# A change to a kernel

A Trainium2 kernel in raw Bass. Each change is traced through the code before it is run; then its result is given, and at the end why.

## The inputs

From the reference program:

~~~python
kernel_name = 'mk_adaln_attn_ffn_d2_seqx_r8_8de148'
~~~

The reference program's inputs, by name, type and shape:

~~~text
x: float32 [16, 128, 128]
cond_1024: float32 [16, 128]
L0_attn_key: float32 [256, 2, 128]
L0_attn_value: float32 [256, 2, 128]
L0_attn_in_proj_weight: float32 [384, 128]
L0_attn_out_weight: float32 [128, 128]
L0_cond2_weight_matrix: float32 [256, 128]
L0_cond2_W_proj: float32 [128, 128]
L0_cond2_b_proj: float32 [128]
L0_ffn_W_fc: float32 [512, 128]
L0_ffn_b_fc: float32 [512]
L0_ffn_A_fc: float32 [16, 128]
L0_ffn_B_fc: float32 [512, 16]
L0_ffn_W_proj: float32 [128, 512]
L0_ffn_b_proj: float32 [128]
L0_ffn_A_proj: float32 [16, 512]
L0_ffn_B_proj: float32 [128, 16]
L1_cond_Wx: float32 [128, 128]
L1_cond_Wh: float32 [128, 128]
L1_cond_b: float32 [128]
L1_attn_w_a: float32 [128, 128]
L1_attn_w_x: float32 [128, 128]
L1_attn_w_out: float32 [128, 64]
L1_attn_mat_v_real: float32 [64, 64]
L1_attn_mat_v_imag: float32 [64, 64]
L1_attn_last_hidden_real: float32 [64]
L1_attn_last_hidden_imag: float32 [64]
L1_cond2_Wxz: float32 [128, 128]
L1_cond2_bxz: float32 [128]
L1_cond2_Whz: float32 [128, 128]
L1_cond2_bhz: float32 [128]
L1_cond2_Wxr: float32 [128, 128]
L1_cond2_bxr: float32 [128]
L1_cond2_Whr: float32 [128, 128]
L1_cond2_bhr: float32 [128]
L1_cond2_Wxh: float32 [128, 128]
L1_cond2_bxh: float32 [128]
L1_cond2_Whh: float32 [128, 128]
L1_cond2_bhh: float32 [128]
L1_cond2_Whq: float32 [128, 128]
L1_cond2_bhq: float32 [128]
L1_ffn_Win: float32 [128, 64]
L1_ffn_bin_: float32 [64]
L1_ffn_W1: float32 [64, 16]
L1_ffn_b1: float32 [64, 16]
L1_ffn_W2: float32 [64, 16]
L1_ffn_b2: float32 [64]
L1_ffn_Wout: float32 [64, 128]
L1_ffn_bout: float32 [128]
~~~

## The kernel

This version passes the check below. Parts that the changes do not touch are left out, as marked.

~~~python
from contextlib import ExitStack
import numpy as np
import concourse.bass as bass
import concourse.mybir as mybir
F32 = mybir.dt.float32
F16 = mybir.dt.float16
BF16 = mybir.dt.bfloat16
I32 = mybir.dt.int32
ACT = mybir.ActivationFunctionType
ALU = mybir.AluOpType
AX = mybir.AxisListType
B, T, D = 16, 128, 128
TOK = B * T
NH, HD = 16, 8
F = 512
FB = F // 128
R = 16
NI = 64
NK = 8
CT = 8
CH = CT * B
NCH = T // CT
TILE = 512
NT = TOK // TILE
HB = B // 2
NEWTON_PER_CHUNK = 3
RSQRT_MAGIC = float(0x5f3759df)
RSQRT_STEPS = 3
QMAX = 127.0
ROUND = 12582912.0
def bc(ap, axis, n):
    v = ap.unsqueeze(axis)
    return v.to_broadcast(list(v.shape[:axis]) + [n] + list(v.shape[axis + 1:]))
def build(nc, d, out):
    with ExitStack() as ctx:
        def sb(name, shape, dt=F32):
            return ctx.enter_context(nc.sbuf_tensor(name, shape, dt))
        def sem(name):
            return ctx.enter_context(nc.semaphore(name))
        psum = ctx.enter_context(nc.psum_tensor("psum", [128, 8, 512], F32))
        bank = [psum[:, i, :] for i in range(8)]
        x_all = sb("x_all", [128, TOK])
        cond = sb("cond", [128, B])
        w_qkv = sb("w_qkv", [128, 3, 128])
        w_o = sb("w_o", [128, 128])
        ident = sb("ident", [128, 128])
        ones = sb("ones", [128, 128])
        kmask = sb("kmask", [128, 8])
        vmask = sb("vmask", [128, 8])
        rep_f = sb("rep_f", [128, CT, 128])
        rep = sb("rep", [128, CT, 128], BF16)
        c2_w = sb("c2_w", [128, 3, 128])
        c2_b = sb("c2_b", [128, 1])
        w_ff = sb("w_ff", [128, 2, F])
        a_ff = sb("a_ff", [R, 128 + F])
        b_ff = sb("b_ff", [R, F + 128])
        bias_ff = sb("bias_ff", [128, FB + 1])
# ... lines 58 to 62 left out
        a_t = sb("a_t", [128, 128])
        a_n = sb("a_n", [128, 128])
# ... lines 65 to 73 left out
        w2 = sb("w2", [128, NK])
        b2 = sb("b2", [64, 1])
        w_y = sb("w_y", [128, 128])
# ... lines 77 to 92 stand in the diff
        psumr = sb("psumr", [128, NH])
        prec = sb("prec", [128, NH])
        pt_par = sb("pt_par", [128, 2, 2, CH])
        attn = sb("attn", [128, NH, HD])
        attn_t = sb("attn_t", [128, CH])
        xx = sb("xx", [128, 2, 128])
        dd = sb("dd", [128, 128])
        two_i = sb("two_i", [128, 128])
        fro = sb("fro", [128, 4])
        wabs = sb("wabs", [128, 2, F])
        wq = sb("wq", [128, 2, F])
        wq2 = sb("wq2", [128, 2, F])
        wmax = sb("wmax", [128, 2])
        wrow = sb("wrow", [2, 128])
        wtop = sb("wtop", [2, 1])
        wdiag = sb("wdiag", [2, 2])
        wscale = sb("wscale", [128, 2])
        wrem = sb("wrem", [128, 3, 2])
        winv = sb("winv", [128, 2])
        w_eff = sb("w_eff", [128, 2, F])
        u_c2 = sb("u_c2", [128, B])
        u_pr = sb("u_pr", [128, B])
# ... lines 115 to 121 left out
        c_hi = sb("c_hi", [128, B], F16)
        c_lo = sb("c_lo", [128, B], F16)
# ... lines 124 to 156 left out
        hg = sb("hg", [128, 2, CT, B])
        hg_hi = sb("hg_hi", [128, B], F16)
        hg_lo = sb("hg_lo", [128, B], F16)
        y_g = sb("y_g", [128, 2 * CH])
        s_ff = sb("s_ff", [128, 2 * CH])
# ... lines 162 to 172 stand in the diff
             "s_psub", "s_exp", "s_psum", "s_prec", "s_pt", "s_ptb", "s_pv", "s_att", "s_attt", "s_attc", "s_o",
             "s_res"))
        (n_t, n_d, n_x, n_ev) = (sem(n) for n in ("n_t", "n_d", "n_x", "n_ev"))
        (f_lg, f_lgc, f_fc, f_ge, f_pr, f_x) = (sem(n) for n in ("f_lg", "f_lgc", "f_fc", "f_ge", "f_pr", "f_x"))
        (split_w, split_b, split_c, r_mm, r_h16, r_h, r_low) = (
            sem(n) for n in ("split_w", "split_b", "split_c", "r_mm", "r_h16", "r_h", "r_low"))
        (a_mm, a_cp, a_sq, a_mag, a_y, a_yy, a_myy, a_den, a_inv, a_root, a_fac, a_a4, a_xc, a_roll, a_xn, u_mm, u_cp, s_init, s_m, s_red, s_s,
         y_mm, x_1, v_inv, v_out) = (sem(n) for n in (
             "a_mm", "a_cp", "a_sq", "a_mag", "a_y", "a_yy", "a_myy", "a_den", "a_inv", "a_root", "a_fac", "a_a4", "a_xc", "a_roll", "a_xn",
             "u_mm", "u_cp", "s_init", "s_m", "s_red", "s_s", "y_mm", "x_1", "v_inv", "v_out"))
        (g_rmm, g_zmm, g_cmm, g_rs, g_zs, g_oz, g_hs, g_rh16, g_rh, g_rlo, g_zhs, g_ps, g_h16, g_h, g_hlo) = (
            sem(n) for n in ("g_rmm", "g_zmm", "g_cmm", "g_rs", "g_zs", "g_oz", "g_hs", "g_rh16", "g_rh", "g_rlo",
                             "g_zhs", "g_ps", "g_h16", "g_h", "g_hlo"))
        (y_pe, y_cp, i_mm, i_cp, q_re, q_mm, q_x, w2_set, o_mm, g_mm, g_cp, stored) = (sem(n) for n in (
            "y_pe", "y_cp", "i_mm", "i_cp", "q_re", "q_mm", "q_x", "w2_set", "o_mm", "g_mm", "g_cp", "stored"))
# ... lines 188 to 202 stand in the diff
                             (w_out2[:, :], "w_out2"), (v_ri[:, :, :], "v_ri"), (h0_ri[:, :], "h0_ri"),
                             (w_gx[:, :, :], "w_gx"), (b_in4[:, :, :], "b_in4"), (w_q[:, :], "w_q"),
                             (b_q[:, :], "b_q"), (w_in[:, :], "w_in"), (b_in[:, :], "b_in"), (w1[:, :], "w1"),
                             (b1[:, :], "b1"), (w2[:, :], "w2"), (b2[:, :], "b2"), (w_y[:, :], "w_y"),
                             (b_y[:, :], "b_y")):
                sp.dma_start(dst, d[src]).then_inc(ld_l1, 16)
            with sp.Fori(0, NCH // 2) as p:
                sp.wait_ge(q_x, p + 1)
# ... lines 211 to 217 stand in the diff
            pool.memset(q_par[:, :, :, :], 0.0).then_inc(zeros_set, 1)
            pool.memset(pt_par[:, :, :, :], 0.0).then_inc(zeros_set, 1)
            pool.memset(vinv_r[:, :], 0.0).then_inc(zeros_set, 1)
            pool.memset(g_out[:, :, :, :], 0.0).then_inc(zeros_set, 1)
            pool.memset(vinv_i[:, :], 0.0).then_inc(zeros_set, 1)
            pool.memset(s_end[:, :, :], 0.0).then_inc(zeros_set, 1)
            pool.wait_ge(ld_att, ATT_LOADS)
            pool.tensor_copy(rep[:, :, :], rep_f[:, :, :]).then_inc(rep_set, 1)
            pool.wait_ge(ld_rec, 16)
# ... lines 227 to 232 stand in the diff
                if i:
                    pool.wait_ge(w2_set, 1)
                pool.tensor_tensor(w2_d[half, :, :], bc(ident[half, half], 1, NK), bc(w2[half, :], 2, 64),
                                   ALU.mult).then_inc(w2_set, 1)
# ... lines 237 to 240 left out
            pool.tensor_tensor(b_r1[:, :, :], b_in4[:, :, :], b_s[:, 0, :, :], ALU.subtract).then_inc(split_b, 1)
# ... lines 242 to 244 left out
            pool.tensor_tensor(b_s[:, 2, :, :], b_r1[:, :, :], b_s[:, 1, :, :], ALU.subtract).then_inc(split_b, 1)
        ZEROS = 7
        FFN_AT = ({0: (1,), 1: (2,), 2: (3, 4), 3: (5, 6), 4: (7,)}, {5: (0,)})
        RELU_AT = ({0: (5,), 1: (6,), 3: (7,)}, {4: (0,), 5: (1, 2), 6: (3, 4)})
        def gate(w, par):
# ... lines 250 to 281 stand in the diff
            def newton_x(n):
# ... lines 283 to 351 stand in the diff
                    pe.wait_ge(f_lgc, t - 1)
                pe.matmul(bank[t % 2][:, :], c2_w[:, 2, :], x_all[:, TILE * t:TILE * t + TILE],
                          start=True, stop=True).then_inc(f_lg, 1)
                pe.wait_ge(f_lgc, t + 1)
                for k in range(FB):
                    if t >= 1:
                        pe.wait_ge(f_ge, FB * (t - 1) + k + 1)
                    pe.matmul(bank[2 + k][:, :], w_eff[:, 0, 128 * k:128 * k + 128], logits[:, t % 2, :],
# ... lines 360 to 362 left out
                for k in range(FB):
                    pe.wait_ge(f_ge, FB * t + k + 1)
                    mm = pe.matmul(bank[6][:, :], w_eff[:, 1, 128 * k:128 * k + 128], g_ff[:, t % 2, k, :],
                                   start=(k == 0), stop=(k == FB - 1))
# ... lines 367 to 369 left out
            for k in range(2):
                mm = pe.matmul(bank[7][:, 128 * k:128 * k + 128], v_ri[:, k, :], w_out2[0:64, :],
# ... lines 372 to 378 left out
            def bias(ps, w, first):
# ... lines 380 to 422 left out
            def tick(k, par, rnn, front, scan, gru, y_, ffn, pair):
                c1, c2, c3, c4 = k - 1, k - 2, k - 3, k - 4
                odd = 1 - par
                for j in range(CT):
# ... lines 427 to 494 left out
                    if front and j == 7:
                        pe.wait_ge(a_xn, c1 + 1)
                        pe.matmul(bank[4][:, 256:384], vinv_i[:, :], xc[:, odd, 0:2, 0:CT, :],
                                  start=False, stop=True).then_inc(u_mm, 1)
                    if j == 7 and rnn is True and not (isinstance(k, int) and k == NCH - 1):
                        pe.wait_ge(r_h16, CT * k + CT)
                        rnn_in(k + 1, odd)
            pe.wait_ge(v_inv, 4)
            rnn_in(0, 0)
# ... lines 504 to 540 stand in the diff
                    if t >= 2 and k == 0:
                        act.wait_ge(f_pr, t - 1)
                    act.activation(g_ff[:, t % 2, k, :], bank[2 + k][:, :], ACT.Gelu,
                                   bias=bias_ff[:, k:k + 1]).then_inc(f_ge, 1)
            act.wait_ge(ld_l1, L1_LOADS)
# ... lines 546 to 549 left out
            def tick(k, par, rnn, front, scan, gru, y_, ffn, pair):
                c1, c2, c3, c4 = k - 1, k - 2, k - 3, k - 4
                odd = 1 - par
                for j in range(CT):
                    cols = slice(B * j, B * j + B)
                    if gru:
# ... lines 556 to 560 left out
                        act.activation(g_omz[:, :], gate(1, odd)[:, cols], ACT.Sigmoid,
                                       scale=-1.0).then_inc(g_oz, 1)
# ... lines 563 to 568 left out
                    if ffn and par == 0 and j == 5:
                        act.wait_ge(g_mm, pair + 1)
                        act.activation(g_s[:, :], bank[7][0:64, 0:2 * CH], ACT.Identity,
                                       bias=b2[:, 0:1]).then_inc(g_cp, 1)
                    if front and j in (4, 5, 6):
                        square_step(c1, j - 4)
                    if front and j == 7:
# ... lines 576 to 582 left out
                        act.activation(xc[:, odd, 0, 1:CT + 1, :], xc[:, odd, 2, 1:CT + 1, :], ACT.Copy,
                                       scale=-1.0).then_inc(a_xn, 1)
# ... lines 585 to 592 left out
                    if y_ and j == 2:
                        act.wait_ge(y_pe, c4 + 1)
                        act.activation(y_g[:, CH * par:CH * par + CH], bank[6][:, CH * par:CH * par + CH],
                                       ACT.Identity, bias=b_q[:, 0:1]).then_inc(y_cp, 1)
                    if front and j == 7:
                        act.wait_ge(u_mm, c1 + 1)
                        u = bank[4][:, 256:384].rearrange("p (c n) -> p n c", c=2)
                        act.activation(u_first[:, :, :], u[:, 0:HB, :], ACT.Copy)
                        act.activation(m3[:, 0:NI - HB, :, 2], u[:, HB:NI, :], ACT.Copy).then_inc(u_cp, 1)
                    if ffn and par == 1 and j == 4:
                        act.wait_ge(i_mm, pair + 1)
                        act.activation(s_ff[:, :], bank[7][:, 256:512], ACT.Identity,
                                       bias=b_in[:, 0:1]).then_inc(i_cp, 1)
                        act.wait_ge(i_cp, pair + 1)
                    if ffn:
                        for kk in RELU_AT[par].get(j, ()):
                            act.activation(relu[:, kk, :], s_ff[:, :], ACT.Relu, bias=b1[:, kk:kk + 1],
                                           scale=w1[:, kk:kk + 1]).then_inc(q_re, 1)
# ... lines 611 to 657 stand in the diff
            dve.scalar_tensor_tensor(wrem[:, 1, :], wrem[:, 0, :], -QMAX - 1, top, ALU.mult, ALU.add).then_inc(s_div, 1)
            dve.wait_ge(s_div, 2)
# ... lines 660 to 695 stand in the diff
                                         ALU.mult, ALU.add).then_inc(n_d, 1)
# ... lines 697 to 758 stand in the diff
                    dve.wait_ge(f_fc, FB * (t - 1))
                dve.tensor_tensor(by_b(logits[:, t % 2, :]), by_b(bank[t % 2][:, :]), bc(u_pr[:, :], 1, TILE // B),
                                  ALU.add).then_inc(f_lgc, 1)
                dve.wait_ge(f_pr, t + 1)
                xt = x_all[:, TILE * t:TILE * t + TILE]
                dve.scalar_tensor_tensor(xt, bank[6][:, :], bias_ff[:, FB:FB + 1], xt,
                                         ALU.add, ALU.add).then_inc(f_x, 1)
            dve.wait_ge(zeros_set, ZEROS)
            dve.wait_ge(n_ev, NEWTON_PER_CHUNK * NCH)
            dve.tensor_copy(vinv_r[0:64, 0:64], xx[0:64, 1, 0:64]).then_inc(v_inv, 1)
            dve.tensor_copy(vinv_r[64:128, 64:128], xx[64:128, 1, 64:128]).then_inc(v_inv, 1)
            dve.tensor_copy(vinv_i[0:64, 0:64], xx[0:64, 1, 64:128]).then_inc(v_inv, 1)
            dve.tensor_scalar(vinv_i[64:128, 64:128], xx[64:128, 1, 0:64], -1.0, None, ALU.mult).then_inc(v_inv, 1)
            dve.wait_ge(ld_l1, L1_LOADS)
# ... lines 773 to 835 left out
            def tick(k, par, rnn, front, scan, gru, y_, ffn, pair):
                c1, c2, c3, c4 = k - 1, k - 2, k - 3, k - 4
                odd = 1 - par
                for j in range(CT):
# ... lines 840 to 883 left out
                    if scan and j == 5:
                        dve.wait_ge(y_mm, c2 + 1)
                        x1 = x_all[:, bass.ds(c2 * CH, CH)]
                        dve.tensor_tensor(x1, bank[6][:, 0:CH], x1, ALU.add).then_inc(x_1, 1)
                    if front and j in (4, 5, 6):
                        rsqrt_y(c1, j - 4)
                    if front and j == 4:
                        a_inverse(c1)
                    if front and j == 6:
                        scan_inputs(c1, odd)
                    if front and j == 7:
                        a_quads(c1)
                    if ffn and par == 0 and j == 6:
                        dve.wait_ge(q_mm, pair + 1)
                        at = bass.ds(pair * 2 * CH, 2 * CH)
# ... lines 899 to 904 stand in the diff
             5 <= k <= NCH + 4, (k - 5) // 2)
    for k in range(5):
        one(k)
    with eng.Fori(0, NCH // 2 - 3) as i:
        tick(2 * i + 5, 1, True, True, True, True, True, True, i)
        tick(2 * i + 6, 0, True, True, True, True, True, True, i)
    for k in range(NCH - 1, NCH + 5):
        one(k)
# ... lines 913 to 969 left out
~~~

## The check

Each version is built for the chip and then run in the instruction-level simulator with its race detector on. The run must end, and the outputs must be finite and agree with the reference within bounds. A version can fail by a data race, a semaphore race, a deadlock, NaN or inf, wrong values, a read of memory that it has not written, or a refusal by the build. The simulator fills memory that was never written with NaN and refuses most reads of bytes that still belong to an earlier tile.

## Change 1, to the kernel above

~~~diff
--- before.py
+++ after.py
@@ -77,16 +77,16 @@
         b_y = sb("b_y", [128, 1])
         prod = sb("prod", [128, NT, TILE])
         wts = sb("wts", [128, TOK])
-        smax = sb("smax", [128, TILE // B])
-        ssum = sb("ssum", [128, TILE // B])
-        srec = sb("srec", [128, TILE // B])
+        smax = sb("smax", [128, NT, TILE // B])
+        ssum = sb("ssum", [128, NT, TILE // B])
+        srec = sb("srec", [128, NT, TILE // B])
         qin = sb("qin", [128, 2, CH])
         q_par = sb("q_par", [128, 2, 2, CH])
         kbd = sb("kbd", [128, 2, CT, 8, 16])
         v_s = sb("v_s", [128, 2, 3, 128], BF16)
         v_r1 = sb("v_r1", [128, 128])
         v_r2 = sb("v_r2", [128, 128])
-        vbd = sb("vbd", [128, CT * 2, 8, 8])
+        vbd = sb("vbd", [128, 2, CT * 2, 8, 8])
         pmax = sb("pmax", [128, NH])
         pshift = sb("pshift", [128, NH, 16])
         probs = sb("probs", [128, NH, 16])
@@ -162,11 +162,16 @@
         relu = sb("relu", [128, NK, 2 * CH])
         w2_d = sb("w2_d", [128, NK, 64])
         g_s = sb("g_s", [64, 2 * CH])
-        ld_x, ld_att, ld_ff, ld_v, ld_rec, ld_l1 = (sem(n) for n in ("ld_x", "ld_att", "ld_ff", "ld_v", "ld_rec", "ld_l1"))
+        ld_w, ld_u, ld_att, ld_ff, ld_v, ld_rec, ld_l1 = (
+            sem(n) for n in ("ld_w", "ld_u", "ld_att", "ld_ff", "ld_v", "ld_rec", "ld_l1"))
+        ld_x = [sem("ld_x" + str(t)) for t in range(NT)]
         zeros_set, rep_set, q_setup, h0_set, s_div = (sem(n) for n in ("zeros_set", "rep_set", "q_setup", "h0_set", "s_div"))
         (c_prod, c_sum, c_max, c_sub, c_exp, c_tot, c_rec, c_wts) = (
             sem(n) for n in ("c_prod", "c_sum", "c_max", "c_sub", "c_exp", "c_tot", "c_rec", "c_wts"))
-        (w_dve, w_pe, w_act) = (sem(n) for n in ("setup_dve", "setup_pe", "setup_act"))
+        (w_abs, w_max, w_row, w_top, w_diag, w_spread, w_scale, w_quot, w_err, w_lora, w_effs) = (sem(n) for n in (
+            "w_abs", "w_max", "w_row", "w_top", "w_diag", "w_spread", "w_scale", "w_quot", "w_err", "w_lora", "w_effs"))
+        (u_1, u_g, u_2, u_w, n_sq, n_fro, n_neg, n_sum, n_rec, n_x0) = (sem(n) for n in (
+            "u_1", "u_g", "u_2", "u_w", "n_sq", "n_fro", "n_neg", "n_sum", "n_rec", "n_x0"))
         (s_qin, s_qkv, s_qpar, s_kbd, s_v1, s_v2, s_vs, s_vrep, s_vbd, s_sc, s_pmax, s_psub, s_exp, s_psum, s_prec,
          s_pt, s_ptb, s_pv, s_att, s_attt, s_attc, s_o, s_res) = (sem(n) for n in (
              "s_qin", "s_qkv", "s_qpar", "s_kbd", "s_v1", "s_v2", "s_vs", "s_vrep", "s_vbd", "s_sc", "s_pmax",
@@ -188,15 +193,15 @@
         block = ctx.enter_context(nc.Block())
         @block.sync
         def _(sp):
-            sp.dma_start(x_all[:, :], d["x"]).then_inc(ld_x, 16)
-            sp.dma_start(cond[:, :], d["cond"]).then_inc(ld_x, 16)
-            for dst, src in ((w_qkv[:, :, :], "w_qkv"), (w_o[:, :], "w_o"), (ident[:, :], "ident"),
+            sp.dma_start(w_ff[:, :, :], d["w_ff"]).then_inc(ld_w, 16)
+            sp.dma_start(ident[:, :], d["ident"]).then_inc(ld_w, 16)
+            for t in range(NT):
+                at = slice(TILE * t, TILE * t + TILE)
+                sp.dma_start(x_all[:, at], d["x"][:, at]).then_inc(ld_x[t], 16)
+            for dst, src in ((w_qkv[:, :, :], "w_qkv"), (w_o[:, :], "w_o"),
                              (kmask[:, :], "kmask"), (vmask[:, :], "vmask"), (rep_f[:, :, :], "rep")):
                 sp.dma_start(dst, d[src]).then_inc(ld_att, 16)
-            for dst, src in ((a_t[:, :], "a_t"), (a_n[:, :], "a_n")):
-                sp.dma_start(dst, d[src]).then_inc(ld_v, 16)
-            for dst, src in ((w_ff[:, :, :], "w_ff"), (a_ff[:, :], "a_ff"), (b_ff[:, :], "b_ff"),
-                             (bias_ff[:, :], "bias_ff"), (c2_w[:, :, :], "c2_w"), (c2_b[:, :], "c2_b")):
+            for dst, src in ((a_ff[:, :], "a_ff"), (b_ff[:, :], "b_ff"), (bias_ff[:, :], "bias_ff")):
                 sp.dma_start(dst, d[src]).then_inc(ld_ff, 16)
             sp.dma_start(w_rec[:, :, :], d["w_rec"]).then_inc(ld_rec, 16)
             for dst, src in ((w_rnn[:, :], "w_rnn"), (w_ax[:, :, :], "w_ax"),
@@ -211,7 +216,7 @@
                 sp.dma_start(out[:, bass.ds(p * 2 * CH, 2 * CH)],
                              x_all[:, bass.ds(p * 2 * CH, 2 * CH)]).then_inc(stored, 16)
             sp.wait_ge(stored, 16 * (NCH // 2))
-        ATT_LOADS, FF_LOADS, V_LOADS, L1_LOADS = 16 * 6, 16 * 6, 16 * 2, 16 * 17
+        W_LOADS, U_LOADS, ATT_LOADS, FF_LOADS, V_LOADS, L1_LOADS = 16 * 2, 16 * 3, 16 * 5, 16 * 3, 16 * 2, 16 * 17
         @block.gpsimd
         def _(pool):
             pool.memset(ones[:, :], 1.0).then_inc(zeros_set, 1)
@@ -227,6 +232,7 @@
             pool.tensor_copy(w_hi[:, :, :], w_rec[:, :, :]).then_inc(split_w, 1)
             pool.wait_ge(split_w, 1)
             pool.tensor_tensor(w_lo[:, :, :], w_rec[:, :, :], w_hi[:, :, :], ALU.subtract).then_inc(split_w, 1)
+            pool.wait_ge(ld_w, W_LOADS)
             pool.wait_ge(ld_l1, L1_LOADS)
             pool.wait_ge(split_w, 2)
             for i, half in enumerate((slice(0, 64), slice(64, 128))):
@@ -250,32 +256,32 @@
             return bank[2 * par + w % 2][:, CH * (w // 2):CH * (w // 2) + CH]
         @block.tensor
         def _(pe):
-            pe.wait_ge(zeros_set, ZEROS)
-            pe.wait_ge(w_dve, 2)
-            pe.matmul(bank[7][:, 0:1], ones[:, :], fro[:, 0:1], start=True, stop=True).then_inc(w_pe, 1)
+            pe.wait_ge(zeros_set, 1)
+            pe.wait_ge(ld_w, W_LOADS)
+            pe.wait_ge(w_max, 1)
+            pe.matmul(bank[6][0:2, 0:128], wmax[:, :], ident[:, :], start=True, stop=True).then_inc(w_row, 1)
+            pe.wait_ge(w_diag, 1)
+            pe.matmul(bank[6][:, 128:130], ones[0:2, :], wdiag[:, :], start=True, stop=True).then_inc(w_spread, 1)
+            pe.wait_ge(ld_u, U_LOADS)
+            pe.matmul(bank[5][:, 0:B], c2_w[:, 0, :], cond[:, :], start=True, stop=True).then_inc(u_1, 1)
+            pe.wait_ge(u_g, 1)
+            pe.matmul(bank[5][:, B:2 * B], c2_w[:, 1, :], u_c2[:, :], start=True, stop=True).then_inc(u_2, 1)
+            pe.wait_ge(n_fro, 1)
+            pe.matmul(bank[7][:, 0:1], ones[:, :], fro[:, 0:1], start=True, stop=True).then_inc(n_sum, 1)
             for t in range(NT):
                 pe.wait_ge(c_prod, t + 1)
-                if t >= 2:
-                    pe.wait_ge(c_sub, t - 1)
-                pe.matmul(bank[t % 2][:, :], ones[:, :], prod[:, t, :], start=True, stop=True).then_inc(c_sum, 1)
-            pe.wait_ge(ld_att, ATT_LOADS)
-            pe.wait_ge(w_dve, 7)
-            pe.matmul(bank[6][0:2, 0:128], wmax[:, :], ident[:, :], start=True, stop=True).then_inc(w_pe, 1)
-            pe.wait_ge(w_dve, 9)
-            pe.matmul(bank[6][:, 128:130], ones[0:2, :], wdiag[:, :], start=True, stop=True).then_inc(w_pe, 1)
-            pe.wait_ge(ld_ff, FF_LOADS)
-            pe.matmul(bank[4][:, :], a_ff[:, 0:128], b_ff[:, 0:F], start=True, stop=True).then_inc(w_pe, 1)
-            for k in range(FB):
-                mm = pe.matmul(bank[5][:, 128 * k:128 * k + 128], a_ff[:, 128 + 128 * k:256 + 128 * k],
-                               b_ff[:, F:F + 128], start=True, stop=True)
-            mm.then_inc(w_pe, 1)
-            pe.matmul(bank[3][:, 0:B], c2_w[:, 0, :], cond[:, :], start=True, stop=True).then_inc(w_pe, 1)
-            pe.wait_ge(w_act, 1)
-            pe.matmul(bank[3][:, 16:16 + B], c2_w[:, 1, :], u_c2[:, :], start=True, stop=True).then_inc(w_pe, 1)
-            pe.wait_ge(w_dve, 17)
+                pe.matmul(bank[t][:, :], ones[:, :], prod[:, t, :], start=True, stop=True).then_inc(c_sum, 1)
+            def low_rank():
+                pe.wait_ge(ld_ff, FF_LOADS)
+                pe.wait_ge(c_sub, 2)
+                pe.matmul(bank[0][:, :], a_ff[:, 0:128], b_ff[:, 0:F], start=True, stop=True)
+                for k in range(FB):
+                    mm = pe.matmul(bank[1][:, 128 * k:128 * k + 128], a_ff[:, 128 + 128 * k:256 + 128 * k],
+                                   b_ff[:, F:F + 128], start=True, stop=True)
+                mm.then_inc(w_lora, 1)
             def newton_t(n):
                 if isinstance(n, int) and n == 0:
-                    pe.wait_ge(w_dve, 6)
+                    pe.wait_ge(n_x0, 1)
                 else:
                     pe.wait_ge(n_ev, n)
                 pe.matmul(bank[7][:, 0:128], a_t[:, :], xx[:, 0, :], start=True, stop=True).then_inc(n_t, 1)
@@ -283,69 +289,86 @@
                 pe.wait_ge(n_d, n + 1)
                 pe.matmul(bank[7][:, 128:256], xx[:, 1, :], dd[:, :], start=True, stop=True)
                 pe.matmul(bank[7][:, 256:384], dd[:, :], xx[:, 1, :], start=True, stop=True).then_inc(n_x, 1)
-            def qkv(c, par, first):
+            def qkv(c, par):
                 pe.wait_ge(s_qin, c + 1)
-                if not first:
+                if not (isinstance(c, int) and c == 0):
+                    pe.wait_ge(s_kbd, c)
                     pe.wait_ge(s_vs, c)
                 pe.matmul(bank[4][:, 0:128], w_qkv[:, 0, :], qin[:, par, :], start=True, stop=True)
                 pe.matmul(bank[4][:, 128:256], w_qkv[:, 1, :], qin[:, par, :], start=True, stop=True)
                 pe.matmul(bank[4][:, 256:384], qin[:, par, :], w_qkv[:, 2, :],
                           start=True, stop=True).then_inc(s_qkv, 1)
-            def attention(c, par, last):
-                n = NEWTON_PER_CHUNK * c
-                pe.wait_ge(s_vs, c + 1)
-                for g in range(4):
-                    for o in range(2):
-                        pos = 2 * g + o
+            def attention(c, par, front, back, ahead, ahead2):
+                n, odd, b = NEWTON_PER_CHUNK * c, 1 - par, c - 1
+                if front:
+                    pe.wait_ge(s_qpar, 2 * c + 2)
+                    pe.wait_ge(s_kbd, c + 1)
+                    if back:
+                        pe.wait_ge(s_psub, c)
+                        newton_x(n - 1)
+                    for g in range(4):
+                        for h in range(2):
+                            for o in range(2):
+                                mm = pe.matmul(psum[32 * g:32 * g + 32, 2 + h, 0:128],
+                                               q_par[64 * h:64 * h + 64, par, o, 32 * g:32 * g + 32],
+                                               kbd[64 * h:64 * h + 64, par, 2 * g + o, :, :],
+                                               start=(o == 0), stop=(o == 1))
+                    mm.then_inc(s_sc, 1)
+                if back:
+                    pe.wait_ge(s_exp, c)
+                    for h in range(2):
+                        mm = pe.transpose(bank[5][:, 128 * h:128 * h + 128], probs[:, 8 * h:8 * h + 8, :], ident[:, :])
+                    mm.then_inc(s_pt, 1)
+                    if not front:
+                        newton_x(n - 1)
+                if front:
+                    pe.wait_ge(s_vs, c + 1)
+                    if back:
+                        pe.wait_ge(s_vbd, 2 * c)
+                    for pos in range(CT):
                         for part in range(3):
                             mm = pe.matmul(bank[pos // 4][:, 128 * (pos % 4):128 * (pos % 4) + 128],
                                            rep[:, pos, :], v_s[:, par, part, :],
                                            start=(part == 0), stop=(part == 2))
-                mm.then_inc(s_vrep, 1)
-                pe.wait_ge(s_qpar, 2 * c + 2)
-                pe.wait_ge(s_kbd, c + 1)
-                newton_t(n)
-                for g in range(4):
-                    for h in range(2):
-                        for o in range(2):
-                            mm = pe.matmul(psum[32 * g:32 * g + 32, 2 + h, 0:128],
-                                           q_par[64 * h:64 * h + 64, par, o, 32 * g:32 * g + 32],
-                                           kbd[64 * h:64 * h + 64, par, 2 * g + o, :, :],
-                                           start=(o == 0), stop=(o == 1))
-                mm.then_inc(s_sc, 1)
-                newton_x(n)
-                if not last:
-                    qkv(c + 1, 1 - par, False)
-                newton_t(n + 1)
-                pe.wait_ge(s_exp, c + 1)
-                for h in range(2):
-                    mm = pe.transpose(bank[5][:, 128 * h:128 * h + 128], probs[:, 8 * h:8 * h + 8, :], ident[:, :])
-                mm.then_inc(s_pt, 1)
-                newton_x(n + 1)
-                pe.wait_ge(s_ptb, 2 * c + 2)
-                pe.wait_ge(s_vbd, 2 * c + 2)
-                for g in range(4):
-                    for h in range(2):
-                        for o in range(2):
-                            mm = pe.matmul(bank[6][32 * g:32 * g + 32, 64 * h:64 * h + 64],
-                                           pt_par[:, o, h, 32 * g:32 * g + 32], vbd[:, 2 * (2 * g + o) + h, :, :],
-                                           start=(o == 0), stop=(o == 1))
-                mm.then_inc(s_pv, 1)
-                newton_t(n + 2)
-                pe.wait_ge(s_att, c + 1)
-                pe.transpose(bank[6][:, 128:256], attn[:, :, :], ident[:, :]).then_inc(s_attt, 1)
-                newton_x(n + 2)
-                pe.wait_ge(s_attc, c + 1)
-                pe.matmul(bank[6][:, 256:384], w_o[:, :], attn_t[:, :], start=True, stop=True).then_inc(s_o, 1)
+                    mm.then_inc(s_vrep, 1)
+                    newton_t(n)
+                if ahead:
+                    qkv(c + 1, odd)
+                if back:
+                    pe.wait_ge(s_ptb, 2 * c)
+                    pe.wait_ge(s_vbd, 2 * c)
+                if front:
+                    newton_x(n)
+                if back:
+                    for g in range(4):
+                        for h in range(2):
+                            for o in range(2):
+                                mm = pe.matmul(bank[6][32 * g:32 * g + 32, 64 * h:64 * h + 64],
+                                               pt_par[:, o, h, 32 * g:32 * g + 32],
+                                               vbd[:, odd, 2 * (2 * g + o) + h, :, :],
+                                               start=(o == 0), stop=(o == 1))
+                    mm.then_inc(s_pv, 1)
+                if front:
+                    newton_t(n + 1)
+                if back:
+                    pe.wait_ge(s_att, c)
+                    pe.transpose(bank[6][:, 128:256], attn[:, :, :], ident[:, :]).then_inc(s_attt, 1)
+                if front:
+                    newton_x(n + 1)
+                if back:
+                    pe.wait_ge(s_attc, c)
+                    pe.matmul(bank[6][:, 256:384], w_o[:, :], attn_t[:, :], start=True, stop=True).then_inc(s_o, 1)
+                if front:
+                    newton_t(n + 2)
+            pe.wait_ge(ld_att, ATT_LOADS)
+            qkv(0, 0)
+            low_rank()
+            pe.wait_ge(zeros_set, ZEROS)
             pe.wait_ge(rep_set, 1)
-            qkv(0, 0, True)
-            attention(0, 0, False)
-            attention(1, 1, False)
-            with pe.Fori(1, NCH // 2 - 1) as i:
-                attention(2 * i, 0, False)
-                attention(2 * i + 1, 1, False)
-            attention(NCH - 2, 0, False)
-            attention(NCH - 1, 1, True)
+            pe.wait_ge(c_sub, NT)
+            pe.wait_ge(w_effs, 2)
+            pe.wait_ge(u_w, 1)
+            run_attention(pe, attention)
             pe.wait_ge(s_res, NCH)
             for t in range(NT):
                 if t >= 2:
@@ -504,37 +527,66 @@
             run_ticks(pe, tick)
         @block.scalar
         def _(act):
+            for dst, src in ((cond[:, :], "cond"), (c2_w[:, :, :], "c2_w"), (c2_b[:, :], "c2_b")):
+                act.dma_start(dst, d[src]).then_inc(ld_u, 16)
+            for dst, src in ((a_t[:, :], "a_t"), (a_n[:, :], "a_n")):
+                act.dma_start(dst, d[src]).then_inc(ld_v, 16)
+            act.wait_ge(ld_w, W_LOADS)
+            act.activation(wabs[:, :, :], w_ff[:, :, :], ACT.Abs).then_inc(w_abs, 1)
+            act.wait_ge(ld_u, U_LOADS)
+            act.wait_ge(u_1, 1)
+            act.activation(u_c2[:, :], bank[5][:, 0:B], ACT.Gelu, bias=c2_b[:, 0:1]).then_inc(u_g, 1)
             for t in range(NT):
                 act.wait_ge(c_sub, t + 1)
                 act.activation(wts[:, TILE * t:TILE * t + TILE], prod[:, t, :], ACT.Exp,
                                scale=float(D) ** -0.5).then_inc(c_exp, 1)
-            act.wait_ge(w_pe, 6)
-            act.activation(u_c2[:, :], bank[3][:, 0:B], ACT.Gelu, bias=c2_b[:, 0:1]).then_inc(w_act, 1)
             def newton_ev(n):
                 act.wait_ge(n_x, n + 1)
                 act.activation(xx[:, :, :], bank[7][:, 128:384], ACT.Copy).then_inc(n_ev, 1)
-            def attention(c, par, last):
-                n = NEWTON_PER_CHUNK * c
-                newton_ev(n)
-                act.wait_ge(s_psub, c + 1)
-                act.activation(probs[:, :, :], pshift[:, :, :], ACT.Exp, scale=HD ** -0.5).then_inc(s_exp, 1)
-                act.wait_ge(s_pt, c + 1)
+            def qkv_parts(c, par):
+                act.wait_ge(s_qkv, c + 1)
                 for o in range(2):
-                    src = bank[5][:, 0:256].rearrange("p (h g o s) -> p h g o s", h=2, g=4, o=2)[:, :, :, o, :]
-                    dst = pt_par[:, o, :, :].rearrange("p h (g o s) -> p h g o s", g=4, o=2)[:, :, :, o, :]
-                    act.activation(dst, src, ACT.Copy).then_inc(s_ptb, 1)
-                newton_ev(n + 1)
-                act.wait_ge(s_attt, c + 1)
-                act.activation(attn_t[:, :], bank[6][:, 128:256], ACT.Copy).then_inc(s_attc, 1)
-                newton_ev(n + 2)
+                    src = bank[4][:, 0:CH].rearrange("p (g o s) -> p g o s", g=4, o=2)[:, :, o, :]
+                    dst = q_par[:, par, o, :].rearrange("p (g o s) -> p g o s", g=4, o=2)[:, :, o, :]
+                    act.activation(dst, src, ACT.Copy).then_inc(s_qpar, 1)
+            def k_heads(c, par, heads):
+                for h in heads:
+                    op = act.activation(kbd[:, par, :, h, :], bank[4][:, 128:256].rearrange("p (o s) -> p o s", o=CT),
+                                        ACT.Copy, scale=kmask[:, h:h + 1])
+                    if h == 7:
+                        op.then_inc(s_kbd, 1)
+            def attention(c, par, front, back, ahead, ahead2):
+                n, odd = NEWTON_PER_CHUNK * c, 1 - par
+                if back:
+                    act.wait_ge(s_pt, c)
+                    for o in range(2):
+                        src = bank[5][:, 0:256].rearrange("p (h g o s) -> p h g o s", h=2, g=4, o=2)[:, :, :, o, :]
+                        dst = pt_par[:, o, :, :].rearrange("p h (g o s) -> p h g o s", g=4, o=2)[:, :, :, o, :]
+                        act.activation(dst, src, ACT.Copy).then_inc(s_ptb, 1)
+                    newton_ev(n - 1)
+                if front:
+                    act.wait_ge(s_psub, c + 1)
+                    if back:
+                        act.wait_ge(s_psum, c)
+                    act.activation(probs[:, :, :], pshift[:, :, :], ACT.Exp, scale=HD ** -0.5).then_inc(s_exp, 1)
+                if ahead:
+                    qkv_parts(c + 1, odd)
+                if front:
+                    newton_ev(n)
+                if ahead:
+                    k_heads(c + 1, odd, range(5))
+                if back:
+                    act.wait_ge(s_attt, c)
+                    act.activation(attn_t[:, :], bank[6][:, 128:256], ACT.Copy).then_inc(s_attc, 1)
+                if front:
+                    newton_ev(n + 1)
+                if ahead:
+                    k_heads(c + 1, odd, range(5, 8))
             act.wait_ge(zeros_set, ZEROS)
-            attention(0, 0, False)
-            attention(1, 1, False)
-            with act.Fori(1, NCH // 2 - 1) as i:
-                attention(2 * i, 0, False)
-                attention(2 * i + 1, 1, False)
-            attention(NCH - 2, 0, False)
-            attention(NCH - 1, 1, True)
+            act.wait_ge(ld_att, ATT_LOADS)
+            qkv_parts(0, 0)
+            k_heads(0, 0, range(8))
+            run_attention(act, attention)
             for t in range(NT):
                 for k in range(FB):
                     act.wait_ge(f_fc, FB * t + k + 1)
@@ -611,47 +663,14 @@
             run_ticks(act, tick)
         @block.vector
         def _(dve):
-            dve.wait_ge(ld_v, V_LOADS)
-            dve.tensor_tensor(dd[:, :], a_n[:, :], a_n[:, :], ALU.mult).then_inc(w_dve, 1)
-            dve.wait_ge(w_dve, 1)
-            dve.tensor_reduce(fro[:, 0:1], dd[:, :], AX.X, ALU.add).then_inc(w_dve, 1)
-            dve.tensor_scalar(a_n[0:64, 64:128], a_n[0:64, 64:128], -1.0, None, ALU.mult).then_inc(w_dve, 1)
-            dve.tensor_scalar(a_t[64:128, 0:64], a_t[64:128, 0:64], -1.0, None, ALU.mult).then_inc(w_dve, 1)
-            dve.wait_ge(ld_x, 32)
-            def by_b(ap):
-                return ap.rearrange("p (t b) -> p t b", b=B)
-            for t in range(NT):
-                dve.tensor_tensor(by_b(prod[:, t, :]), by_b(x_all[:, TILE * t:TILE * t + TILE]),
-                                  bc(cond[:, :], 1, TILE // B), ALU.mult).then_inc(c_prod, 1)
-            dve.wait_ge(w_pe, 1)
-            dve.reciprocal(fro[:, 1:2], bank[7][:, 0:1]).then_inc(w_dve, 1)
-            dve.wait_ge(w_dve, 5)
-            dve.tensor_scalar(xx[:, 0, :], a_t[:, :], fro[:, 1:2], 2.0, ALU.mult, ALU.mult)
-            dve.tensor_scalar(xx[:, 1, :], a_n[:, :], fro[:, 1:2], 2.0, ALU.mult, ALU.mult).then_inc(w_dve, 1)
-            for t in range(NT):
-                dve.wait_ge(c_sum, t + 1)
-                dve.tensor_reduce(smax[:, :], by_b(bank[t % 2][:, :]), AX.X, ALU.max).then_inc(c_max, 1)
-                dve.wait_ge(c_max, t + 1)
-                dve.tensor_tensor(by_b(prod[:, t, :]), by_b(bank[t % 2][:, :]), bc(smax[:, :], 2, B),
-                                  ALU.subtract).then_inc(c_sub, 1)
-                dve.wait_ge(c_exp, t + 1)
-                wt = wts[:, TILE * t:TILE * t + TILE]
-                dve.tensor_reduce(ssum[:, :], by_b(wt), AX.X, ALU.add).then_inc(c_tot, 1)
-                dve.wait_ge(c_tot, t + 1)
-                dve.reciprocal(srec[:, :], ssum[:, :]).then_inc(c_rec, 1)
-                dve.wait_ge(c_rec, t + 1)
-                dve.tensor_tensor(by_b(wt), by_b(wt), bc(srec[:, :], 2, B), ALU.mult).then_inc(c_wts, 1)
-            dve.wait_ge(ld_ff, FF_LOADS)
-            dve.wait_ge(zeros_set, ZEROS)
-            dve.scalar_tensor_tensor(wabs[:, :, :], w_ff[:, :, :], -1.0, w_ff[:, :, :],
-                                     ALU.mult, ALU.max).then_inc(q_setup, 1)
-            dve.wait_ge(q_setup, 1)
-            dve.tensor_reduce(wmax[:, :], wabs[:, :, :], AX.X, ALU.max).then_inc(w_dve, 1)
-            dve.wait_ge(w_pe, 2)
-            dve.tensor_reduce(wtop[:, :], bank[6][0:2, 0:128], AX.X, ALU.max).then_inc(w_dve, 1)
-            dve.wait_ge(w_dve, 8)
-            dve.tensor_scalar(wdiag[:, :], ident[0:2, 0:2], wtop[:, 0:1], None, ALU.mult).then_inc(w_dve, 1)
-            dve.wait_ge(w_pe, 3)
+            dve.wait_ge(w_abs, 1)
+            dve.wait_ge(ld_w, W_LOADS)
+            dve.tensor_reduce(wmax[:, :], wabs[:, :, :], AX.X, ALU.max).then_inc(w_max, 1)
+            dve.wait_ge(w_row, 1)
+            dve.tensor_reduce(wtop[:, :], bank[6][0:2, 0:128], AX.X, ALU.max).then_inc(w_top, 1)
+            dve.wait_ge(w_top, 1)
+            dve.tensor_scalar(wdiag[:, :], ident[0:2, 0:2], wtop[:, 0:1], None, ALU.mult).then_inc(w_diag, 1)
+            dve.wait_ge(w_spread, 1)
             top = bank[6][:, 128:130]
             dve.tensor_scalar(wrem[:, 0, :], top, 1.0 / QMAX, None, ALU.mult).then_inc(s_div, 1)
             dve.wait_ge(s_div, 1)
@@ -660,36 +679,46 @@
             dve.tensor_tensor(wrem[:, 2, :], wrem[:, 1, :], wrem[:, 0, :], ALU.add).then_inc(s_div, 1)
             dve.wait_ge(s_div, 3)
             dve.scalar_tensor_tensor(wscale[:, :], wrem[:, 2, :], 1.0 / QMAX, wrem[:, 0, :],
-                                     ALU.mult, ALU.add).then_inc(w_dve, 1)
-            dve.wait_ge(w_dve, 10)
+                                     ALU.mult, ALU.add).then_inc(w_scale, 1)
+            dve.wait_ge(w_scale, 1)
             dve.reciprocal(winv[:, :], wscale[:, :]).then_inc(s_div, 1)
             dve.wait_ge(s_div, 4)
             for k in range(2):
-                dve.tensor_scalar(wq[:, k, :], w_ff[:, k, :], winv[:, k:k + 1], None,
-                                  ALU.mult).then_inc(w_dve, 1)
-            dve.wait_ge(w_dve, 12)
+                dve.tensor_scalar(wq[:, k, :], w_ff[:, k, :], winv[:, k:k + 1], None, ALU.mult).then_inc(w_quot, 1)
+            dve.wait_ge(w_quot, 2)
             dve.tensor_scalar(wq2[:, :, :], wq[:, :, :], ROUND, ROUND, ALU.add, ALU.subtract).then_inc(q_setup, 1)
+            dve.wait_ge(q_setup, 1)
+            dve.tensor_scalar(wq[:, :, :], wq2[:, :, :], -QMAX - 1, QMAX, ALU.max, ALU.min).then_inc(q_setup, 1)
             dve.wait_ge(q_setup, 2)
-            dve.tensor_scalar(wq[:, :, :], wq2[:, :, :], -QMAX - 1, QMAX, ALU.max, ALU.min).then_inc(q_setup, 1)
-            dve.wait_ge(q_setup, 3)
             for k in range(2):
                 dve.scalar_tensor_tensor(wq2[:, k, :], wq[:, k, :], wscale[:, k:k + 1], w_ff[:, k, :],
-                                         ALU.mult, ALU.subtract).then_inc(w_dve, 1)
-            dve.wait_ge(w_dve, 14)
-            dve.tensor_tensor(wq[:, :, :], w_ff[:, :, :], wq2[:, :, :], ALU.add).then_inc(q_setup, 1)
-            dve.wait_ge(q_setup, 4)
-            dve.wait_ge(w_pe, 5)
-            for k in range(2):
-                dve.scalar_tensor_tensor(w_eff[:, k, :], bank[4 + k][:, :], 2.0, wq[:, k, :],
-                                         ALU.mult, ALU.add).then_inc(w_dve, 1)
-            dve.wait_ge(w_pe, 7)
-            dve.tensor_copy(u_pr[:, :], bank[3][:, 16:16 + B]).then_inc(w_dve, 1)
-            dve.tensor_copy(c_hi[:, :], cond[:, :]).then_inc(split_c, 1)
-            dve.wait_ge(split_c, 1)
-            dve.tensor_tensor(c_lo[:, :], cond[:, :], c_hi[:, :], ALU.subtract).then_inc(split_c, 1)
-            dve.tensor_scalar(two_i[:, :], ident[:, :], 2.0, None, ALU.mult).then_inc(q_setup, 1)
-            dve.wait_ge(q_setup, 5)
-            dve.wait_ge(c_wts, NT)
+                                         ALU.mult, ALU.subtract).then_inc(w_err, 1)
+            dve.wait_ge(ld_v, V_LOADS)
+            dve.tensor_tensor(dd[:, :], a_n[:, :], a_n[:, :], ALU.mult).then_inc(n_sq, 1)
+            dve.wait_ge(n_sq, 1)
+            dve.tensor_reduce(fro[:, 0:1], dd[:, :], AX.X, ALU.add).then_inc(n_fro, 1)
+            dve.tensor_scalar(a_n[0:64, 64:128], a_n[0:64, 64:128], -1.0, None, ALU.mult).then_inc(n_neg, 1)
+            dve.tensor_scalar(a_t[64:128, 0:64], a_t[64:128, 0:64], -1.0, None, ALU.mult).then_inc(n_neg, 1)
+            def by_b(ap):
+                return ap.rearrange("p (t b) -> p t b", b=B)
+            def cond_prod(t):
+                dve.wait_ge(ld_x[t], 16)
+                dve.tensor_tensor(by_b(prod[:, t, :]), by_b(x_all[:, TILE * t:TILE * t + TILE]),
+                                  bc(cond[:, :], 1, TILE // B), ALU.mult).then_inc(c_prod, 1)
+            def cond_shift(t):
+                dve.wait_ge(c_sum, t + 1)
+                dve.tensor_reduce(smax[:, t, :], by_b(bank[t][:, :]), AX.X, ALU.max).then_inc(c_max, 1)
+                dve.wait_ge(c_max, t + 1)
+                dve.tensor_tensor(by_b(prod[:, t, :]), by_b(bank[t][:, :]), bc(smax[:, t, :], 2, B),
+                                  ALU.subtract).then_inc(c_sub, 1)
+            def cond_norm(t):
+                dve.wait_ge(c_exp, t + 1)
+                wt = by_b(wts[:, TILE * t:TILE * t + TILE])
+                dve.tensor_reduce(ssum[:, t, :], wt, AX.X, ALU.add).then_inc(c_tot, 1)
+                dve.wait_ge(c_tot, t + 1)
+                dve.reciprocal(srec[:, t, :], ssum[:, t, :]).then_inc(c_rec, 1)
+                dve.wait_ge(c_rec, t + 1)
+                dve.tensor_tensor(wt, wt, bc(srec[:, t, :], 2, B), ALU.mult).then_inc(c_wts, 1)
             def newton_d(n):
                 dve.wait_ge(n_t, n + 1)
                 dve.scalar_tensor_tensor(dd[:, :], bank[7][:, 0:128], -1.0, two_i[:, :],
@@ -697,62 +726,102 @@
             def q_in(c, par):
                 dve.tensor_tensor(qin[:, par, :], x_all[:, bass.ds(c * CH, CH)], wts[:, bass.ds(c * CH, CH)],
                                   ALU.mult).then_inc(s_qin, 1)
-            def kv(c, par):
+            def v_parts(c, par):
+                v = bank[4][:, 256:384]
                 dve.wait_ge(s_qkv, c + 1)
-                for o in range(2):
-                    src = bank[4][:, 0:CH].rearrange("p (g o s) -> p g o s", g=4, o=2)[:, :, o, :]
-                    dst = q_par[:, par, o, :].rearrange("p (g o s) -> p g o s", g=4, o=2)[:, :, o, :]
-                    dve.tensor_copy(dst, src).then_inc(s_qpar, 1)
-                v = bank[4][:, 256:384]
+                dve.wait_ge(s_kbd, c + 1)
                 dve.tensor_copy(v_s[:, par, 0, :], v).then_inc(s_v1, 1)
                 dve.wait_ge(s_v1, 2 * c + 1)
                 dve.tensor_tensor(v_r1[:, :], v, v_s[:, par, 0, :], ALU.subtract).then_inc(s_v1, 1)
-                dve.tensor_tensor(kbd[:, par, :, :, :], bc(bank[4][:, 128:256].rearrange("p (o s) -> p o s", o=CT), 2, 8),
-                                  bc(bc(kmask[:, :], 1, CT), 3, 16), ALU.mult).then_inc(s_kbd, 1)
                 dve.wait_ge(s_v1, 2 * c + 2)
                 dve.tensor_copy(v_s[:, par, 1, :], v_r1[:, :]).then_inc(s_v2, 1)
                 dve.wait_ge(s_v2, c + 1)
                 dve.tensor_tensor(v_s[:, par, 2, :], v_r1[:, :], v_s[:, par, 1, :], ALU.subtract).then_inc(s_vs, 1)
-            def attention(c, par, last):
-                n = NEWTON_PER_CHUNK * c
-                if not last:
-                    q_in(c + 1, 1 - par)
-                dve.wait_ge(s_vrep, c + 1)
-                for k in range(2):
-                    dve.tensor_tensor(vbd[:, 8 * k:8 * k + 8, :, :],
-                                      bank[k][:, :].rearrange("p (o h e) -> p o h e", o=8, h=8),
-                                      bc(bc(vmask[:, :], 1, 8), 3, 8), ALU.mult).then_inc(s_vbd, 1)
-                newton_d(n)
-                dve.wait_ge(s_sc, c + 1)
-                sc = psum[:, 2:4, 0:128].rearrange("p k (h t) -> p k h t", h=8)
-                dve.tensor_reduce(pmax[:, :].rearrange("p (k h) -> p k h", k=2), sc, AX.X, ALU.max).then_inc(s_pmax, 1)
-                dve.wait_ge(s_pmax, c + 1)
-                dve.tensor_tensor(pshift[:, :, :].rearrange("p (k h) t -> p k h t", k=2), sc,
-                                  bc(pmax[:, :].rearrange("p (k h) -> p k h", k=2), 3, 16), ALU.subtract).then_inc(s_psub, 1)
-                if not last:
-                    kv(c + 1, 1 - par)
-                newton_d(n + 1)
-                dve.wait_ge(s_exp, c + 1)
-                dve.tensor_reduce(psumr[:, :], probs[:, :, :], AX.X, ALU.add).then_inc(s_psum, 1)
-                dve.wait_ge(s_psum, c + 1)
-                dve.reciprocal(prec[:, :], psumr[:, :]).then_inc(s_prec, 1)
-                dve.wait_ge(s_prec, c + 1)
-                dve.wait_ge(s_pv, c + 1)
-                dve.tensor_tensor(attn[:, :, :], bank[6][:, 0:128].rearrange("p (h e) -> p h e", h=NH),
-                                  bc(prec[:, :], 2, HD), ALU.mult).then_inc(s_att, 1)
-                newton_d(n + 2)
-                dve.wait_ge(s_o, c + 1)
-                xc_ = x_all[:, bass.ds(c * CH, CH)]
-                dve.tensor_tensor(xc_, bank[6][:, 256:384], xc_, ALU.add).then_inc(s_res, 1)
+            def attention(c, par, front, back, ahead, ahead2):
+                n, odd = NEWTON_PER_CHUNK * c, 1 - par
+                if back:
+                    dve.wait_ge(s_exp, c)
+                    dve.tensor_reduce(psumr[:, :], probs[:, :, :], AX.X, ALU.add).then_inc(s_psum, 1)
+                if front:
+                    dve.wait_ge(s_sc, c + 1)
+                    sc = psum[:, 2:4, 0:128].rearrange("p k (h t) -> p k h t", h=8)
+                    dve.tensor_reduce(pmax[:, :].rearrange("p (k h) -> p k h", k=2), sc, AX.X, ALU.max).then_inc(s_pmax, 1)
+                if back:
+                    dve.wait_ge(s_psum, c)
+                    dve.reciprocal(prec[:, :], psumr[:, :]).then_inc(s_prec, 1)
+                if front:
+                    dve.wait_ge(s_pmax, c + 1)
+                    dve.tensor_tensor(pshift[:, :, :].rearrange("p (k h) t -> p k h t", k=2), sc,
+                                      bc(pmax[:, :].rearrange("p (k h) -> p k h", k=2), 3, 16),
+                                      ALU.subtract).then_inc(s_psub, 1)
+                    newton_d(n)
+                    dve.wait_ge(s_vrep, c + 1)
+                    for k in range(2):
+                        if k and back:
+                            dve.wait_ge(s_prec, c)
+                            dve.wait_ge(s_pv, c)
+                            dve.tensor_tensor(attn[:, :, :], bank[6][:, 0:128].rearrange("p (h e) -> p h e", h=NH),
+                                              bc(prec[:, :], 2, HD), ALU.mult).then_inc(s_att, 1)
+                        dve.tensor_tensor(vbd[:, par, 8 * k:8 * k + 8, :, :],
+                                          bank[k][:, :].rearrange("p (o h e) -> p o h e", o=8, h=8),
+                                          bc(bc(vmask[:, :], 1, 8), 3, 8), ALU.mult).then_inc(s_vbd, 1)
+                elif back:
+                    dve.wait_ge(s_prec, c)
+                    dve.wait_ge(s_pv, c)
+                    dve.tensor_tensor(attn[:, :, :], bank[6][:, 0:128].rearrange("p (h e) -> p h e", h=NH),
+                                      bc(prec[:, :], 2, HD), ALU.mult).then_inc(s_att, 1)
+                if front:
+                    newton_d(n + 1)
+                if ahead2:
+                    q_in(c + 2, par)
+                if back:
+                    dve.wait_ge(s_o, c)
+                    xc_ = x_all[:, bass.ds((c - 1) * CH, CH)]
+                    dve.tensor_tensor(xc_, bank[6][:, 256:384], xc_, ALU.add).then_inc(s_res, 1)
+                if front:
+                    newton_d(n + 2)
+                if ahead:
+                    v_parts(c + 1, odd)
+            dve.wait_ge(ld_u, U_LOADS)
+            cond_prod(0)
+            dve.wait_ge(n_sum, 1)
+            dve.reciprocal(fro[:, 1:2], bank[7][:, 0:1]).then_inc(n_rec, 1)
+            cond_prod(1)
+            cond_shift(0)
+            cond_prod(2)
+            cond_shift(1)
+            dve.wait_ge(n_rec, 1)
+            dve.wait_ge(n_neg, 2)
+            dve.tensor_scalar(xx[:, 0, :], a_t[:, :], fro[:, 1:2], 2.0, ALU.mult, ALU.mult)
+            dve.tensor_scalar(xx[:, 1, :], a_n[:, :], fro[:, 1:2], 2.0, ALU.mult, ALU.mult).then_inc(n_x0, 1)
+            cond_norm(0)
+            dve.wait_ge(c_wts, 1)
             q_in(0, 0)
-            kv(0, 0)
-            attention(0, 0, False)
-            attention(1, 1, False)
-            with dve.Fori(1, NCH // 2 - 1) as i:
-                attention(2 * i, 0, False)
-                attention(2 * i + 1, 1, False)
-            attention(NCH - 2, 0, False)
-            attention(NCH - 1, 1, True)
+            cond_prod(3)
+            q_in(1, 1)
+            cond_shift(2)
+            cond_norm(1)
+            cond_shift(3)
+            cond_norm(2)
+            cond_norm(3)
+            dve.wait_ge(ld_att, ATT_LOADS)
+            dve.wait_ge(zeros_set, ZEROS)
+            v_parts(0, 0)
+            dve.wait_ge(w_err, 2)
+            dve.tensor_tensor(wq[:, :, :], w_ff[:, :, :], wq2[:, :, :], ALU.add).then_inc(q_setup, 1)
+            dve.tensor_scalar(two_i[:, :], ident[:, :], 2.0, None, ALU.mult).then_inc(q_setup, 1)
+            dve.wait_ge(u_2, 1)
+            dve.tensor_copy(u_pr[:, :], bank[5][:, B:2 * B]).then_inc(u_w, 1)
+            dve.tensor_copy(c_hi[:, :], cond[:, :]).then_inc(split_c, 1)
+            dve.wait_ge(split_c, 1)
+            dve.tensor_tensor(c_lo[:, :], cond[:, :], c_hi[:, :], ALU.subtract).then_inc(split_c, 1)
+            dve.wait_ge(q_setup, 4)
+            dve.wait_ge(w_lora, 1)
+            for k in range(2):
+                dve.scalar_tensor_tensor(w_eff[:, k, :], bank[k][:, :], 2.0, wq[:, k, :],
+                                         ALU.mult, ALU.add).then_inc(w_effs, 1)
+            dve.wait_ge(c_wts, NT)
+            run_attention(dve, attention)
             for t in range(NT):
                 dve.wait_ge(f_lg, t + 1)
                 if t >= 2:
@@ -899,6 +968,15 @@
                         dve.scalar_tensor_tensor(x_all[:, at], bank[7][:, 256:512], b_y[:, 0:1], x_all[:, at],
                                                  ALU.add, ALU.add).then_inc(q_x, 1)
             run_ticks(dve, tick)
+def run_attention(eng, attention):
+    def one(c):
+        attention(c, c % 2, c < NCH, c >= 1, c + 1 < NCH, c + 2 < NCH)
+    one(0)
+    with eng.Fori(0, NCH // 2 - 2) as i:
+        attention(2 * i + 1, 1, True, True, True, True)
+        attention(2 * i + 2, 0, True, True, True, True)
+    for c in range(NCH - 3, NCH + 1):
+        one(c)
 def run_ticks(eng, tick):
     def one(k):
         tick(k, k % 2, k < NCH, 1 <= k <= NCH, 2 <= k <= NCH + 1, 3 <= k <= NCH + 2, 4 <= k <= NCH + 3,
~~~

### Trace

1. The hunks in order.
   - Buffers: `smax/ssum/srec` gain an NT axis and `vbd` gains a parity axis.
   - Semaphores: `ld_w`, `ld_u`, four `ld_x[t]` and named setup semaphores replace `w_dve/w_pe/w_act`.
   - Sync loads: w_ff and ident come first, then x in four tiles. The ATT list has 5 loads and FF has 3.
   - Constants: W 2, U 3, ATT 5, FF 3, V 2 (times 16).
   - Pool: an extra `ld_w` wait.
   - PE: new setup order (banks 6, 5, 7, 0-3), `low_rank` in banks 0/1, and attention with the back half of chunk c-1 inside iteration c.
   - ACT: issues five DMAs, does Abs, and takes over the q and k evacuation.
   - DVE: new setup order, `v_parts`, `cond_*`, and pipelined attention.
   - `run_attention`: new driver.

2. Load counts. ACT issues cond, c2_w and c2_b on `ld_u` (48) and a_t and a_n on `ld_v` (32). Sync puts 2 on `ld_w`, 1 on each `ld_x[t]`, 5 on `ld_att` and 3 on `ld_ff`. Every wait asks for the full total, so completion order among the DMAs does not matter.

3. Moved reads: who waits for ident, cond and bias_ff?
   - ident: PE, DVE and Pool each wait `ld_w`.
   - cond: PE and DVE wait `ld_u`.
   - kmask: ACT waits `ld_att`. vmask: DVE waits it.
   - bias_ff: ACT reads it after `f_fc` and DVE after `f_pr`, both raised by PE after `ld_ff`.
   - x: DVE waits each `ld_x[t]`. Later PE reads follow `s_res`, which DVE raises.
   
   These close.

4. Setup, the weight chain. Abs raises `w_abs`, then `w_max` 1, and PE writes bank 6 after `zeros_set` 1. The first Pool memset is `ones`, so is 1 enough? The increments come from one engine's stream, and `ones` is the first. Next come `w_row`, `w_top`, `w_diag` and `w_spread`. Each read of bank 6 ends before PE rewrites it, because `w_diag` follows the `wtop` read. The later `top` reads finish before `n_fro`, which PE needs before it goes on. `q_setup` counts round 1, clamp 2, add 3, `two_i` 4. The waits are 1, 2 and 4. The add waits `w_err` 2.

5. Setup, the cycle question. PE goes u_1, `u_g`, u_2, `n_fro`, n_sum, then `c_prod` 1..4. DVE raises `n_fro` before `cond_prod(0)` and waits `n_sum` after it. `cond_shift(0)` needs `c_sum` 1, which is available. `cond_norm(0)` needs `c_exp` 1, and ACT reaches it after `u_1`. `cond_prod(3)` needs only its load, so PE's `c_prod` 4 is met. PE then runs `qkv(0,0)` on `s_qin` 1, and `low_rank` on `c_sub` 2, after which banks 0/1 have no reader. ACT finishes four exps and then evacuates q and k. DVE's `v_parts(0,0)` waits `s_kbd` 1. `w_lora` gives `w_effs` 2. No cycle is found.

6. The Newton start. `fro[:,1:2]` is written under `n_rec` and waited. The negations are waited with `n_neg` 2. The first `xx` half has no increment. VectorE is strict FIFO, so `n_x0` on the second half covers both. `dd` and `two_i` are written before `newton_d(0)`. Bank 7 is read by the reciprocal before `n_x0`, so `newton_t(0)` is clear of it.

7. Driver. NCH = 16. `one(0)` runs, then `Fori(0, 6)` gives c = 1..12, then c = 13..16. At c=16 front is false and back true, with par 0 and odd 1, and chunk 15 used parity 1. `ahead2` at c=14 is false, so `q_in` ends at 15. Newton steps: c=15 does t(45..47), the last x(47) and ev(47) run at c=16, and d(47) at c=15. That gives `n_ev` 48 as the later wait asks.

8. Middle trip c=5 (n=15), PE.
   - Waits `s_qpar` 12, `s_kbd` 6, `s_psub` 5, and `newton_x(14)` waits `n_d` 15.
   - Scores go to banks 2/3, whose last reader raised `s_psub` 5.
   - Transposes to bank 5 wait `s_exp` 5. The old bank 5 readers ended before the `s_ptb` 8 waited in trip 4.
   - vrep waits `s_vs` 6 and `s_vbd` 10, so banks 0/1 are free.
   - `newton_t(15)` waits `n_ev` 15, raised by `newton_ev(14)` early in ACT's trip 5.
   - `qkv(6)` waits `s_qin` 7 (from `q_in(6)` in trip 4), `s_kbd` 6 and `s_vs` 6, so bank 4 is free.
   - pv waits `s_ptb` 10 and `s_vbd` 10.

9. Does pv(5) into bank 6 collide with the residual read of trip 4? No direct `s_res` wait exists. DVE's `newton_d(14)` is issued after that residual, and PE waits `n_d` 15 in `newton_x(14)`. The Trainium skill's PSUM page says ScalarE and VectorE queues are strict FIFO, so the residual is complete by then. At c=16 the same holds through `n_d` 48. Closed.

10. Bank 4, ACT against DVE, which share a collision hazard even for two reads. ACT reads q in `qkv_parts` and k in `k_heads(range(5))` and `range(5, 8)`, and raises `s_kbd` only at h=7. `v_parts` waits `s_kbd` c+1 before its first read of `v`. PE needs both `s_kbd` and `s_vs` for the next qkv. No overlap. In bank 6, attn_t waits `s_attt`, which follows `s_att`, and the residual waits `s_o`, which follows `s_attc`.

11. SBUF reuse at c=5.
   - `vbd[par]` (slot 1) was read by pv of chunk 3 in trip 4. DVE waits `s_vrep` 6, issued later on PE, where matmuls complete in order.
   - `probs` is overwritten after `s_pt` 5 and `s_psum` 5.
   - `pshift` is overwritten after `s_exp` 5.
   - `pt_par` is overwritten after `s_pt` 5, past the previous pv.
   - `kbd[odd]`/`q_par[odd]` for chunk 6 follow `s_qkv` 7, past scores(4).
   - `qin[par]` for chunk 7 follows `s_vrep` 6, past qkv(5).
   - `v_s[odd]` was last read by vrep(4).
   - `attn` and `attn_t` were last read before the o matmul of trip 4, which `s_o` 4 covers.

12. Cycle test inside the trip. DVE writes `vbd` half 0, then waits `s_pv` 5. PE's pv needs `n_d` 16, given by `newton_d(15)` before `s_vrep`. Half 1 waits for attn, but PE needs `s_vbd` 12 only in trip 6. PE's `newton_t(16)` needs `n_ev` 16, ahead of ACT's `s_attt` wait. `newton_x(16)` needs `n_d` 17, after half 1. `newton_t(17)` needs `n_ev` 17, placed after `s_attc`. `v_parts(6)` needs `s_kbd` 7, which ACT gives last. Every wait has an earlier producer.

13. The end. FFN starts after `s_res` 16. ACT's `newton_ev(47)` precedes the last `attn_t` copy, so bank 7 is free too. c=16 waits `s_exp` 16, `s_ptb` 32 and `s_vbd` 32, and all are reached.

14. Legality and values. ACT Abs and Copy with a [128,1] `scale` are ordinary ACTIVATE forms. ACT may read PSUM and issue DMAs. `kmask` scaling per head equals the former broadcast product. All eight heads of all positions are written. Buffers grow by 4096 + 1152 bytes per partition. Many allocations are left out, so no total is formed. Left-out lines might use `w_pe` or `ld_x`, and nothing printed does.

15. Weighing. No fault was found. The riskiest new access is pv writing bank 6 while the previous residual could still read it. It is closed by `pe.wait_ge(n_d, n + 1)` in `newton_x(n - 1)`, with DVE's in-order stream behind it. A pass is expected, the remaining doubt being left-out lines and space.

Verdict before the run: it passes the check (chance of passing: 86 in 100).

### Result

The version passed the check.

## Why change 1 passed

A near version failed with a semaphore race:

~~~text
SemaphoreRace: DVE (I-4016) waits for semaphore $102 ld_x >= 16, which can be met by SP (I-54) (incremented it to 16) and also by SP (I-57) (incremented it to 64): on hardware the wait may pass after either.
~~~

From that version to this one:

~~~diff
--- before.py
+++ after.py
@@ -163,6 +163,7 @@
         w2_d = sb("w2_d", [128, NK, 64])
         g_s = sb("g_s", [64, 2 * CH])
-        ld_w, ld_u, ld_x, ld_att, ld_ff, ld_v, ld_rec, ld_l1 = (
-            sem(n) for n in ("ld_w", "ld_u", "ld_x", "ld_att", "ld_ff", "ld_v", "ld_rec", "ld_l1"))
+        ld_w, ld_u, ld_att, ld_ff, ld_v, ld_rec, ld_l1 = (
+            sem(n) for n in ("ld_w", "ld_u", "ld_att", "ld_ff", "ld_v", "ld_rec", "ld_l1"))
+        ld_x = [sem("ld_x" + str(t)) for t in range(NT)]
         zeros_set, rep_set, q_setup, h0_set, s_div = (sem(n) for n in ("zeros_set", "rep_set", "q_setup", "h0_set", "s_div"))
         (c_prod, c_sum, c_max, c_sub, c_exp, c_tot, c_rec, c_wts) = (
@@ -197,5 +198,5 @@
             for t in range(NT):
                 at = slice(TILE * t, TILE * t + TILE)
-                sp.dma_start(x_all[:, at], d["x"][:, at]).then_inc(ld_x, 16)
+                sp.dma_start(x_all[:, at], d["x"][:, at]).then_inc(ld_x[t], 16)
             for dst, src in ((w_qkv[:, :, :], "w_qkv"), (w_o[:, :], "w_o"),
                              (kmask[:, :], "kmask"), (vmask[:, :], "vmask"), (rep_f[:, :, :], "rep")):
@@ -305,4 +306,5 @@
                     if back:
                         pe.wait_ge(s_psub, c)
+                        newton_x(n - 1)
                     for g in range(4):
                         for h in range(2):
@@ -318,5 +320,6 @@
                         mm = pe.transpose(bank[5][:, 128 * h:128 * h + 128], probs[:, 8 * h:8 * h + 8, :], ident[:, :])
                     mm.then_inc(s_pt, 1)
-                    newton_x(n - 1)
+                    if not front:
+                        newton_x(n - 1)
                 if front:
                     pe.wait_ge(s_vs, c + 1)
@@ -332,9 +335,10 @@
                 if ahead:
                     qkv(c + 1, odd)
-                if front:
-                    newton_x(n)
                 if back:
                     pe.wait_ge(s_ptb, 2 * c)
                     pe.wait_ge(s_vbd, 2 * c)
+                if front:
+                    newton_x(n)
+                if back:
                     for g in range(4):
                         for h in range(2):
@@ -699,5 +703,5 @@
                 return ap.rearrange("p (t b) -> p t b", b=B)
             def cond_prod(t):
-                dve.wait_ge(ld_x, 16 * (t + 1))
+                dve.wait_ge(ld_x[t], 16)
                 dve.tensor_tensor(by_b(prod[:, t, :]), by_b(x_all[:, TILE * t:TILE * t + TILE]),
                                   bc(cond[:, :], 1, TILE // B), ALU.mult).then_inc(c_prod, 1)
~~~

The place where it could most easily have broken is the load of `x_all` in four tiles. Each tile's DMA now has its own semaphore, `.then_inc(ld_x[t], 16)`, and `cond_prod` waits `dve.wait_ge(ld_x[t], 16)`. Only one DMA can bring that semaphore to 16.

In the near version all four DMAs raised one `ld_x`, and DVE waited `16 * (t + 1)`. The message names DVE (I-4016) waiting for 16, which SP (I-54) or SP (I-57) could meet. The likely pair is the DMAs of tiles 0 and 3. The rule is in the message and also in the Trainium skill's DMA page: DMAs in flight that share a semaphore can fill each other's count, so a wait for 16 does not prove that tile 0 has landed.

The other two differing places move `newton_x(n - 1)` ahead of the scores and `newton_x(n)` behind the waits on `s_ptb` and `s_vbd`. The message does not concern them. In the passing version the first keeps the `n_d` wait ahead of pv; in the near version that wait also stood before pv, inside the transpose block.

The trace in hindsight. The forecast was right. Step 2 touched the deciding point: one DMA for each `ld_x[t]`, and every wait asks for the full total. It did not say what a shared semaphore would do, and step 15 ranked bank 6 as the riskiest access instead. Step 3's "Later PE reads follow `s_res`" holds in the printed order.

Step 9's "At c=16 the same holds through `n_d` 48" is right, since `newton_x(47)` waits 48. One slip is in step 11: `attn_t` was not last read before the o matmul of trip 4, because that matmul itself reads it. ACT overwrites `attn_t` only after `s_attt` 5, which PE raises after that matmul in its own order, so the conclusion stands. Steps 14 and 15 rested on left-out lines for space and for other uses of `w_pe` and `ld_x`; the pass settles both for the build and the simulator, while no run on a chip is shown.

To carry over. When one load is split into several DMAs that a consumer waits for piece by piece, check that each piece has its own semaphore, that the wait is for the total of all of them, or that every increment the wait does not count is ordered after the wait or after the increments it counts.
